# Two network layers: selective scan with routed adapters, then ALiBi attention

A Trainium2 kernel in raw Bass, and a series of changes to it. Each change is traced through the code, then its result is given.

The kernel issues one hand-written instruction stream per engine and orders them with named semaphores, with SBUF buffers at fixed offsets and the eight PSUM banks held as one tensor `ps`. In the selective scan TensorE broadcasts B and C rows into `B_BANK` and `C_BANK`, ScalarE copies the C row and computes decay factors, VectorE forms the driven input and runs the recurrence, GpSimd multiplies by C, and TensorE sums over the states. In attention, 8 groups of 4 heads pass through 36 steps each: `scores` and `maximum` run 48 steps ahead to find the row shift, `transposed_scores` and `ACT.Exp` fill four `prob` slots, and `weighted_values` accumulates into banks 6 and 7. `evacuate`, `back` and `normalise` then copy, transpose and scale each half on ScalarE, TensorE and VectorE. Counting semaphores such as `st_mm`, `exp_done`, `pv_done`, `ot_evac`, `ot_tr` and `ao_done` order these steps.

## The inputs

The reference program's inputs, by name, type and shape:

~~~text
L0_attn_x: float32 [1, 1024, 512]
L0_attn_A_log: float32 [512, 16]
L0_attn_D: float32 [512]
L0_attn_x_proj_w: float32 [48, 512]
L0_attn_dt_proj_w: float32 [512, 16]
L0_attn_dt_proj_b: float32 [512]
L0_ffn_base_W: float32 [512, 512]
L0_ffn_base_b: float32 [512]
L0_ffn_router_W: float32 [15, 512]
L0_ffn_router_b: float32 [15]
L0_ffn_A: float32 [8, 16, 512]
L0_ffn_B: float32 [8, 512, 16]
L0_ffn_expert_map: int32 [15]
L0_c: float32 [1, 512]
L0_wmod: float32 [512, 3072]
L1_attn_w_attn: float32 [512, 1536]
L1_attn_b_attn: float32 [1536]
L1_attn_w_proj: float32 [512, 512]
L1_attn_b_proj: float32 [512]
L1_ffn_w_gate: float32 [1376, 512]
L1_ffn_w_up: float32 [1376, 512]
L1_ffn_w_down: float32 [512, 1376]
L1_c: float32 [1, 512]
L1_wmod: float32 [512, 3072]
~~~

## The kernel

This version passes the check below. Parts that the changes do not touch are left out, as marked.

~~~python
import math
from contextlib import ExitStack
import numpy as np
import concourse.bass as bass
from concourse import mybir
SQRT_HALF = 0.5 ** 0.5
P = 128
T, D = 1024, 512
NT, DC = T // P, D // P
HALF = 512
NS, RANK = 16, 16
E, R, NR = 8, 16, 15
NH, HD = 32, 16
GH = 4
NG = NH // GH
INTER = 1376
IC = (INTER + P - 1) // P
EPS = 1e-5
QK_ORDER = (0, 4, 1, 5, 2, 6, 3, 7)
QK_FIRST = 2
V_FIRST = 1
LEAD = 12
MAGIC = 12582912.0
LOW = -3e38
ATT_K = 96
ATT_R = 3
ATT_A = 24
ATT_S = ATT_K + ATT_A
ATT_ALL = ATT_S + ATT_R
PARTS_Q = (0, 0, 1, 1, 0, 2)
PARTS_K = (0, 1, 0, 1, 2, 0)
# ... lines 32 to 35 left out
ALU = mybir.AluOpType
ACT = mybir.ActivationFunctionType
AX = mybir.AxisListType.X
UNITS = (
# ... lines 40 to 43 left out
    ((1, 512, 512, 0),),
    ((2, 512, 512, 0),),
    ((3, 512, 512, 0),),
    ((4, 512, 512, 0),),
    ((5, 640, 384, 0), (7, 896, 128, 384)),
)
NU = len(UNITS)
FU = NU * GH
U_A = 3
SUNITS = tuple(u for i in range(NT) for u in
               [(None, i, kb) for kb in range(i // 4 * 4, i + 1)] + [(j, i, 0) for j in range(GH) if i >= 4])
SU = len(SUNITS)
assert SU == FU
S_ALL = NG * SU
S_PRO = SU + LEAD
T_AT = 4
S_RING, S_POS, T_POS = [], [], []
for n_ in range(S_ALL + 1):
    if (n_ % SU == T_AT and n_ > SU) or n_ == S_ALL:
# ... lines 63 to 67 left out
C_BANK, B_BANK, DA_BANK = 4, 5, 6
def program(nc, a, out):
    ctx = ExitStack()
    with ctx:
        KB = 1024
        base = 16512
        def at(name, kb, shape, dt=F32, off=0):
            return nc.alloc_sbuf_tensor_at(name, shape, dt, offset=base + int(kb * KB) + off)
        x_tok = at("x_tok", 0, [P, NT, D])
# ... lines 77 to 81 left out
        def tiny(name, shape, dt=F32):
            n = int(np.prod(shape[1:])) * (2 if dt == BF16 else 4)
            t = nc.alloc_sbuf_tensor_at(name, shape, dt, offset=base + small[0])
            small[0] += (n + 31) // 32 * 32
            assert small[0] <= 30 * KB
            return t
# ... lines 88 to 107 left out
        F_AT, H_AT, WP_AT, G_AT = 32, 80, 96, 104
# ... lines 109 to 111 left out
        OT = at("OT", F_AT + 43, [P, T])
        hT = at("hT", H_AT, [P, DC, T])
        AO = at("AO", H_AT, [P, NT, D])
# ... lines 115 to 119 left out
        dtw = at("dtw", G_AT + 8, [RANK, D], off=2304 + 2048 + 1024)
        wattn = at("wattn", G_AT + 16, [P, DC, 3 * D])
        dtT = at("dtT", G_AT + 40, [P, DC, T])
        uT = at("uT", G_AT + 56, [P, DC, T])
        RG = G_AT + 72
        sp_log = at("sp_log", RG, [P, DC, HALF])
        sp_exp = at("sp_exp", RG + 8, [P, DC, HALF])
        sp_w = at("sp_w", RG + 16, [P, DC, HALF])
        dBx = at("dBx", RG + 8, [P, DC, HALF])
        hs = at("hs", RG, [P, DC, HALF])
        hC = at("hC", RG + 16, [P, DC, HALF])
        C_sb = at("C_sb", RG + 24, [P, 2, HALF])
        dtin = at("dtin", RG + 24, [RANK, T])
        BCs = at("BCs", WP_AT + 4, [96, T], BF16)
        zb = at("zb", WP_AT + 6, [P, HALF], BF16)
        mid = at("mid", 16, [2 * NS, T], BF16)
        bcf = at("bcf", WP_AT, [2 * NS, T])
        lgt = at("lgt", RG, [P, NT, NR])
        prb = at("prb", RG + 1, [P, NT, NR])
# ... lines 139 to 156 left out
        V = at("V", G_AT + 70, [P, NT, NH, 32])
# ... lines 158 to 166 left out
        AOT = at("AOT", G_AT, [P, DC, T])
# ... lines 168 to 177 left out
        ps = ctx.enter_context(nc.psum_tensor("ps", [P, 8, HALF], F32))
        parts_dram = nc.dram_tensor("parts_dram", (3, 2 * D, T), BF16, kind="Internal").ap()
        sems = {}
        def sem(name):
            if name not in sems:
                sems[name] = ctx.enter_context(nc.semaphore(name))
            return sems[name]
        for n in ("in_c in_x in_id in_misc in_l0 in_lf in_attn in_proj in_gate in_up in_down wd_p0 wd_p1 wd_p2 wd_r0 wd_r1 in_att "
                  "c_exp c_silu mod_acc mod_prod mod_mm mod_done mod_rest negA setup "
                  "ln_ve ln_rstd ln_norm ln_tr ln_hT "
                  "xp_mm xp_dt xp_bc dt_mm sp_e sp_w sp_act sp_lo sp_dve sp_free "
                  "b_mm c_mm c_evac da_done dbx_done scan_done st_done hc_done sum_done y_done ym yt "
                  "x0 ar_mm r_soft r_exp hw_done hw_tr hw_evac f0_mm f0_y x1 x1pre bias0 "
                  "qk_mm qk_evac qk_split v_mm v_done "
                  "s_mm m_done r_part rec_done r_rdy rt_mm rt_evac st_mm exp_done pv_done ot_evac ot_tr ao_done v_ones "
                  "aot_tr aot_evac pj_mm pj_y x2 x2pre bias1 "
                  "g_mm f_exp f_sgn f_y0 f_out dn_mm dn_y0 dn_sgn dn_y dn_done out_dma dchain pchain achain").split():
            sem(n)
        in_wm = [[sem(f"in_wm{l}{k}") for k in range(DC)] for l in range(2)]
        qk_wr = [sem(f"qk_wr{i}") for i in range(3)]
        stk = [sem(f"stk{i}") for i in range(3)]
        rrow = [sem(f"rrow{i}") for i in range(3)]
        S = sems
        block = ctx.enter_context(nc.Block())
        def half(h):
            return slice(h * HALF, (h + 1) * HALF)
        def tile(t):
            return slice(t * P, (t + 1) * P)
        def s_steps(t, k):
            return max(0, S_PRO * ((t - V_FIRST) * DC + k + 1) // ((NT - V_FIRST) * DC))
        def scan_turns(eng, body):
            for h in range(2):
                body(h, 0, h == 0, False)
                with eng.Fori(1, NS // 2 - 1) as m:
                    body(h, m, False, False)
                body(h, NS // 2 - 1, False, True)
        def M_of(i):
            return min(P, INTER - (i % IC) * P)
        @block.sync
        def _(sp):
            def load(dst, src, s):
                sp.dma_start(dst, src).then_inc(s, 16)
# ... lines 220 to 246 left out
            def load_rows(s):
                for j in range(GH):
                    load(stack[s][ATT_K:ATT_S, 0, j, :].bitcast(U16), a["qconst"], S["in_att"])
                    load(stack[s][ATT_S:ATT_ALL, 1, j, :].bitcast(U16), a["kones"], S["in_att"])
# ... lines 251 to 278 left out
            def load_shift(g):
                sp.wait_ge(S["rt_evac"], g + 1)
                for r in range(3):
                    load(stack[g % 3][ATT_S + r:ATT_S + r + 1, 0, :, :]
                         .rearrange("o h (i c) -> o (h i) c", c=P), r3[:, r, :], rrow[g % 3])
# ... lines 284 to 287 left out
            for g in range(NG):
                if g + 1 < NG:
                    load_shift(g + 1)
                sp.wait_ge(S["st_mm"], FU * (g + 1))
                if g + 3 < NG:
                    load_stack(g + 3)
            load(wu[:], a["wu"].rearrange("(k p) n -> p k n", p=P), S["in_up"])
            sp.wait_ge(S["pv_done"], NG * NU)
            sp.wait_ge(S["ao_done"], 2 * NG)
            load(wd[:, 0:IC - 1, :], a["wd"][0:(IC - 1) * P, :].rearrange("(k p) n -> p k n", p=P), S["in_down"])
            load(wd[0:INTER - (IC - 1) * P, IC - 1, :], a["wd"][(IC - 1) * P:INTER, :], S["in_down"])
# ... lines 299 to 303 left out
        def _(pool):
            n = [0]
            def link(ins):
                n[0] += 1
                ins.then_inc(S["pchain"], 1)
                pool.wait_ge(S["pchain"], n[0])
# ... lines 310 to 313 left out
            def ln_rstd(l, h):
                pool.wait_ge(S["ln_ve"], 2 * l + h + 1)
                pool.tensor_tensor(rstd[:, 4 * h:4 * h + 4], veps[:, 4 * h:4 * h + 4], mhalf[:, 0:4], ALU.pow) \
                    .then_inc(S["ln_rstd"], 1)
            def pre_add(l, s, row):
                for t in range(NT):
                    pool.wait_ge(S["ln_norm"], NT * l + t + 1)
                    pool.tensor_tensor(x_tok[:, t, :], x_tok[:, t, :], row, ALU.add).then_inc(S[s], 1)
# ... lines 322 to 326 left out
                    for c_ in range(DC):
                        pool.wait_ge(S["sp_e"], DC * h + c_ + 1)
                        pool.tensor_tensor(uT[:, c_, half(h)], sp_exp[:, c_, :], uT[:, c_, half(h)], ALU.subtract) \
                            .then_inc(S["sp_lo"], 1)
                pool.wait_ge(S["sp_dve"], i + 1)
                link(pool.tensor_tensor(dtT[:, c, half(h)], dtT[:, c, half(h)], sp_log[:, c, :], ALU.add))
                pool.tensor_tensor(uT[:, c, half(h)], dtT[:, c, half(h)], hT[:, c, half(h)], ALU.mult) \
                    .then_inc(S["sp_free"], 1)
            pool.wait_ge(S["sp_free"], 2 * DC)
            def scan(h, m, first_, last):
                for o in range(2):
                    N = m * 2 + (16 * h + o)
                    pool.wait_ge(S["c_evac"], N + 1)
                    for c in range(DC):
                        pool.wait_ge(S["scan_done"], N * DC + (c + 1))
                        if not (first_ and o == 0):
                            pool.wait_ge(S["sum_done"], N * DC + (c - 3))
                        pool.tensor_tensor(hC[:, c, :], hs[:, c, :], C_sb[:, o, :], ALU.mult) \
                            .then_inc(S["hc_done"], 1)
            scan_turns(pool, scan)
            ln_rstd(1, 0)
            ln_rstd(1, 1)
            pool.wait_ge(S["bias0"], 16 * 5 + 1)
            pre_add(1, "x1pre", bbc[:])
            pool.wait_ge(S["mod_prod"], 2)
            link(pool.tensor_tensor(wmod[:, 0, :], wmod[:, 0, :], wmod[:, 1, :], ALU.add))
            pool.wait_ge(S["mod_prod"], DC)
            link(pool.tensor_tensor(wmod[:, 2, :], wmod[:, 2, :], wmod[:, 3, :], ALU.add))
            pool.tensor_tensor(wmod[:, 0, :], wmod[:, 0, :], wmod[:, 2, :], ALU.add).then_inc(S["mod_acc"], 1)
            ln_rstd(2, 0)
            ln_rstd(2, 1)
            pool.wait_ge(S["x1"], NT)
            pool.memset(V[:, :, :, HD:32], 1.0).then_inc(S["v_ones"], 1)
            pool.wait_ge(S["bias1"], 16 * 2 + 1)
            pre_add(2, "x2pre", bpc[:])
            ln_rstd(3, 0)
            ln_rstd(3, 1)
            for i in range(IC + 1):
                for part, k in ((0, i), (1, i - 1)):
                    if 0 <= k < IC:
                        M = M_of(k)
                        pool.wait_ge(S[f"wd_p{part}"], k + 1)
                        pool.tensor_tensor(wd[0:M, k, :], wd[0:M, k, :], wdp[0:M, part, k, :], ALU.subtract) \
                            .then_inc(S[f"wd_r{part}"], 1)
        @block.scalar
        def _(act):
            n = [0]
            def link(ins):
                n[0] += 1
                ins.then_inc(S["achain"], 1)
                act.wait_ge(S["achain"], n[0])
            A_ = act.activation
            act.preload_act_table_set("natural_log_exp_and_others")
            act.wait_ge(S["in_c"], 16)
            A_(ce[:], cc[:], ACT.Exp, scale=-1.0).then_inc(S["c_exp"], 1)
            def ln_out(l, layer, jshift, jscale, halves=(0, 1)):
                for h in halves:
                    act.wait_ge(S["ln_tr"], NT * l + 4 * h + 4)
                    if h == 0:
                        act.wait_ge(S["mod_done"], layer + 1)
                    for c in range(DC):
                        A_(hT[:, c, half(h)], ps[:, 4 * h + c, :], ACT.Identity,
                           scale=modc[:, layer, jscale, c:c + 1], bias=modc[:, layer, jshift, c:c + 1]) \
                            .then_inc(S["ln_hT"], 1)
            act.wait_ge(S["in_misc"], 16 * 6)
            A_(nA[:], nA[:], ACT.Exp).then_inc(S["negA"], 1)
            ln_out(0, 0, 0, 1)
            for h in range(2):
                for c in range(DC):
# ... lines 396 to 398 left out
                        act.wait_ge(S["sp_free"], c + 1)
                    link(A_(sp_log[:, c, :], ps[:, 4 * h + c, :], ACT.Abs, bias=dtb[:, c:c + 1]))
                    link(A_(sp_exp[:, c, :], sp_log[:, c, :], ACT.Exp, scale=-1.0))
                    A_(uT[:, c, half(h)], sp_exp[:, c, :], ACT.Square, scale=SQRT_HALF).then_inc(S["sp_e"], 1)
                for c in range(DC):
                    act.wait_ge(S["sp_w"], DC * h + c + 1)
                    A_(sp_log[:, c, :], sp_w[:, c, :], ACT.Ln).then_inc(S["sp_act"], 1)
            act.wait_ge(S["sp_free"], 2 * DC)
            act.wait_ge(S["negA"], 2)
            def scan(h, m, first_, last):
                for o in range(2):
                    N = m * 2 + (16 * h + o)
                    act.wait_ge(S["c_mm"], N + 1)
                    if not first_:
                        act.wait_ge(S["hc_done"], N * DC - 4)
                    A_(C_sb[:, o, :], ps[:, C_BANK, :], ACT.Copy).then_inc(S["c_evac"], 1)
                    for c in range(DC):
                        if not (first_ and o == 0 and c < 2):
                            act.wait_ge(S["scan_done"], N * DC + (c - 1))
                        A_(ps[:, DA_BANK + c % 2, :], dtT[:, c, half(h)], ACT.Exp,
                           scale=nA[:, bass.ds(m * 2 + (o + c * NS), 1)]).then_inc(S["da_done"], 1)
            scan_turns(act, scan)
            ln_out(1, 0, 3, 4)
            for k in range(DC):
                act.wait_ge(in_wm[1][k], 16)
                A_(wmod[:, k, :], wmod[:, k, :], ACT.Identity, scale=sc[:, 1, k:k + 1]).then_inc(S["mod_prod"], 1)
            act.wait_ge(S["r_soft"], 1)
            A_(prb[:], lgt[:], ACT.Exp).then_inc(S["r_exp"], 1)
            for b in range(2):
                act.wait_ge(S["hw_tr"], 4 * b + 4)
                A_(hwT[:, half(b)], ps[:, b, :], ACT.Copy).then_inc(S["hw_evac"], 1)
            ln_out(2, 1, 0, 1, (0,))
            for i in range(16):
# ... lines 432 to 437 left out
                A_(qkf[:, i % 2, :], ps[:, i % 4, :], ACT.Identity, bias=bqk[:, ob:ob + 1],
                   scale=1.0 / HD if ob < DC else 1.0).then_inc(S["qk_evac"], 1)
            def evacuate(g, b):
                act.wait_ge(S["pv_done"], g * NU + (U_A + 1 if b == 0 else NU))
                if g:
                    act.wait_ge(S["ot_tr"], 2 * (g - 1) + b + 1)
                A_(OT[:, half(b)], ps[:, 6 + b, :], ACT.Copy).then_inc(S["ot_evac"], 1)
            for F in range(NG * FU):
                g, f = F // FU, F % FU
                u, j = F // GH, F % GH
                act.wait_ge(S["st_mm"], F + 1)
                if j == 0 and u >= 4:
                    act.wait_ge(S["pv_done"], u - 3)
                A_(prob[:, u % 4, j, :], ps[:, 3 + F % 3, :], ACT.Exp).then_inc(S["exp_done"], 1)
                if g and f == 4:
                    evacuate(g - 1, 1)
                if f == 20:
                    evacuate(g, 0)
            evacuate(NG - 1, 1)
            for h in range(2):
                act.wait_ge(S["aot_tr"], 4 * h + 4)
                for c in range(DC):
                    A_(AOT[:, c, half(h)], ps[:, 4 * h + c, :], ACT.Copy).then_inc(S["aot_evac"], 1)
            ln_out(3, 1, 3, 4, (0,))
            for i in range(2 * IC):
                if i == 1:
                    ln_out(3, 1, 3, 4, (1,))
                ib, s = i % IC, i % 2
                M = min(P, INTER - ib * P)
                for part in range(3):
                    k = i - part
                    if 0 <= k < IC:
                        if part == 0 and k == 0:
                            act.wait_ge(S["in_down"], 32)
                        if part:
                            act.wait_ge(S[f"wd_r{part - 1}"], k + 1)
                        A_(wdp[0:M_of(k), part, k, :], wd[0:M_of(k), k, :], ACT.Copy).then_inc(S[f"wd_p{part}"], 1)
                act.wait_ge(S["g_mm"], i + 1)
                if i >= 2:
                    act.wait_ge(S["f_y0"], i - 1)
                link(A_(f_e[0:M, s, :], ps[0:M, 2 * s, :], ACT.Exp, scale=-1.0))
                link(A_(f_e[0:M, s, :], f_e[0:M, s, :], ACT.Ln, bias=1.0))
                A_(f_e[0:M, s, :], f_e[0:M, s, :], ACT.Exp, scale=-1.0).then_inc(S["f_exp"], 1)
                act.wait_ge(S["f_y0"], i + 1)
                if i >= 2:
                    act.wait_ge(S["f_out"], i - 1)
                A_(f_s[0:M, s, :], f_y[0:M, s, :], ACT.Sign).then_inc(S["f_sgn"], 1)
            for t in range(NT):
                act.wait_ge(S["dn_y0"], t + 1)
                if t >= 2:
                    act.wait_ge(S["dn_y"], t - 1)
                A_(f_s[:, t % 2, :], f_y[:, t % 2, :], ACT.Sign).then_inc(S["dn_sgn"], 1)
        @block.tensor
        def _(pe):
            mm = pe.matmul
            def ln_transpose(l, h):
                for t in range(4 * h, 4 * h + 4):
                    pe.wait_ge(S["ln_norm"], NT * l + t + 1)
                    for c in range(DC):
                        ins = pe.transpose(ps[:, 4 * h + c, (t % 4) * P:(t % 4 + 1) * P],
                                           xn[:, t % 2, c * P:(c + 1) * P], identf[:])
                    ins.then_inc(S["ln_tr"], 1)
            def modulations(layer, cols, rows, bank):
                pe.wait_ge(S["mod_acc"], layer + 1)
                for j in cols:
                    for c in range(DC):
                        ins = mm(ps[:, bank, j * DC + c:j * DC + c + 1], wmod[:, 0, j * D + c * P:j * D + (c + 1) * P],
                           ones[:, 0:1], start=True, stop=True)
                for r, j in enumerate(rows):
                    ins = mm(ps[:, bank + 1 + r, :], ones[:], wmod[:, 0, j * D:(j + 1) * D], start=True, stop=True)
                ins.then_inc(S["mod_mm"], 1)
# ... lines 509 to 520 left out
                pe.wait_ge(S["xp_dt"], h + 1)
                for c in range(DC):
                    mm(ps[:, 4 * h + c, :], dtw[:, c * P:(c + 1) * P], dtin[:, half(h)], start=True, stop=True) \
                        .then_inc(S["dt_mm"], 1)
            pe.wait_ge(S["sp_dve"], 2)
            pe.wait_ge(S["sp_e"], 2)
            modulations(0, (2, 3, 4), (5,), 0)
            def broadcast(h, n, guarded):
                if guarded:
                    pe.wait_ge(S["dbx_done"], n * DC + 16 * h * DC)
                mm(ps[:, B_BANK, :], sel[:, bass.ds(n, 1)].to_broadcast([96, P]), BCs[:, half(h)],
                   start=True, stop=True).then_inc(S["b_mm"], 1)
                if guarded:
                    pe.wait_ge(S["c_evac"], n + 16 * h)
                mm(ps[:, C_BANK, :], sel[:, bass.ds(n + NS, 1)].to_broadcast([96, P]), BCs[:, half(h)],
                   start=True, stop=True).then_inc(S["c_mm"], 1)
            def scan(h, m, first_, last):
                if isinstance(m, int) and m == 0:
                    if h == 0:
                        pe.wait_ge(S["in_misc"], 16 * 6)
                        pe.wait_ge(S["xp_bc"], 2)
                        pe.wait_ge(S["sp_dve"], 2 * DC)
                        pe.wait_ge(S["sp_act"], 2 * DC)
                        pe.wait_ge(S["mod_rest"], 1)
                    else:
                        pe.wait_ge(S["x0"], 4)
                    for c in range(DC):
                        mm(ps[:, c, :], zb[:, 0:P], zb[:], start=True, stop=False, skip_group_check=True)
                    broadcast(h, 0, h > 0)
                for o in range(2):
                    N = m * 2 + (16 * h + o)
                    for c in range(DC):
                        if c == 1 and not (last and o == 1):
                            broadcast(h, m * 2 + (1 + o), True)
                        pe.wait_ge(S["hc_done"], N * DC + (c + 1))
                        mm(ps[:, c, :], identf[:], hC[:, c, :], start=False, stop=False,
                           skip_group_check=True).then_inc(S["sum_done"], 1)
                if last:
                    for c in range(DC):
                        ins = mm(ps[:, c, :], zb[:, 0:P], zb[:], start=False, stop=True, skip_group_check=True)
                    ins.then_inc(S["y_done"], 1)
                    pe.wait_ge(S["ym"], 4 * h + 4)
                    for t in range(4):
                        for c in range(DC):
                            ins = pe.transpose(ps[:, t, c * P:(c + 1) * P],
                                               dtT[:, c, (4 * h + t) * P:(4 * h + t + 1) * P], identf[:])
                        ins.then_inc(S["yt"], 1)
            scan_turns(pe, scan)
            pe.wait_ge(S["x0"], NT)
# ... lines 570 to 578 left out
            def base_out(t):
                for k in range(DC):
                    mm(ps[:, 4 + t % 4, :], hT[:, k, tile(t)], wbase[:, k, :], start=(k == 0), stop=False)
            def lora_out(t):
                mm(ps[:, 4 + t % 4, :], hwT[:, tile(t)], wlb[:], start=False, stop=True).then_inc(S["f0_mm"], 1)
# ... lines 584 to 612 left out
            def ring_free(pos):
                if pos >= 3:
                    what, k = S_RING[pos - 3]
                    if what == "S":
                        pe.wait_ge(S["m_done"], k + 1)
                    else:
                        pe.wait_ge(S["rt_evac"], k + 1)
            def shift_transpose(g):
                ring_free(T_POS[g])
                pe.wait_ge(S["r_rdy"], g + 1)
                pe.transpose(ps[0:GH * NT, T_POS[g] % 3, 0:P], rr[:], identf[:]).then_inc(S["rt_mm"], 1)
            def scores(n):
                g, (j, i, kb) = n // SU, SUNITS[n % SU]
                if n % SU == T_AT and g:
                    shift_transpose(g - 1)
                if n % SU == 0:
                    pe.wait_ge(stk[g % 3], 16 * 26 * (g // 3 + 1))
                    if g == 2:
                        pe.wait_ge(S["in_att"], 16 * (1 + 3 * 2 * GH))
                ring_free(S_POS[n])
                bank = S_POS[n] % 3
                qk = stack[g % 3]
                if j is None:
                    for j_ in range(GH):
                        ins = mm(ps[:, bank, tile(j_)], qk[0:ATT_S, 0, j_, tile(i)], qk[0:ATT_S, 1, j_, tile(kb)],
                                 start=True, stop=kb < i)
                        if kb == i:
                            ins = mm(ps[:, bank, tile(j_)], negm[:], identb[:], start=False, stop=True)
                else:
                    ins = mm(ps[:, bank, :], qk[0:ATT_S, 0, j, tile(i)], qk[0:ATT_S, 1, j, 0:HALF], start=True, stop=True)
                ins.then_inc(S["s_mm"], 1)
            def transposed_scores(F):
                g, u, j = F // FU, F // GH % NU, F % GH
                if F % FU == 0:
                    pe.wait_ge(rrow[g % 3], 16 * 3 * (g // 3 + 1))
                if F >= 3:
                    pe.wait_ge(S["exp_done"], F - 2)
                bank = 3 + F % 3
                qk = stack[g % 3]
                for kb, q0, w, col in UNITS[u]:
                    diag = q0 == kb * P
                    ins = mm(ps[:, bank, col:col + w], qk[0:ATT_ALL, 1, j, tile(kb)], qk[0:ATT_ALL, 0, j, q0:q0 + w],
                             start=True, stop=not diag)
                    if diag:
                        ins = mm(ps[:, bank, col:col + P], identb[:], negm[:], start=False, stop=True)
                ins.then_inc(S["st_mm"], 1)
            def weighted_values(U, piece):
                g, u = U // NU, U % NU
                if piece == 0:
                    if u == 0 and g:
                        pe.wait_ge(S["ao_done"], 2 * g - 1)
                    if u == 2 and g:
                        pe.wait_ge(S["ao_done"], 2 * g)
                    pe.wait_ge(S["exp_done"], GH * (U + 1))
                kb, q0, w, col = UNITS[u][piece]
                b = q0 // HALF
                for j in range(GH):
                    ins = mm(ps[32 * j:32 * j + 32, 6 + b, q0 % HALF:q0 % HALF + w],
                             V[:, kb, g * GH + j, :], prob[:, U % 4, j, col:col + w],
                             start=(kb == 0), stop=(u == NU - 1 or (u == U_A and b == 0)), skip_group_check=True)
                if piece == len(UNITS[u]) - 1:
                    ins.then_inc(S["pv_done"], 1)
            def back(g, b):
                pe.wait_ge(S["ot_evac"], 2 * g + b + 1)
                for t in range(4):
                    ins = pe.transpose(ps[:, 6 + b, tile(t)], OT[:, (4 * b + t) * P:(4 * b + t + 1) * P], identf[:])
                ins.then_inc(S["ot_tr"], 1)
            pe.wait_ge(S["qk_evac"], 16)
            pe.wait_ge(S["in_att"], 16 * (1 + 2 * 2 * GH))
            n = 0
            for t in range(NT):
# ... lines 684 to 688 left out
                    if k == DC - 1:
                        ins.then_inc(S["v_mm"], 1)
                    while n < s_steps(t, k):
                        scores(n)
                        n += 1
            pe.wait_ge(S["v_done"], NT)
            pe.wait_ge(S["v_ones"], 1)
            for F in range(NG * FU):
                g, f = F // FU, F % FU
                U, j = F // GH - 1, F % GH
                if F + S_PRO < S_ALL:
                    scores(F + S_PRO)
                if F + S_PRO == S_ALL + T_AT:
                    shift_transpose(NG - 1)
                transposed_scores(F)
                if U >= 0 and 0 <= j - 2 < len(UNITS[U % NU]):
                    weighted_values(U, j - 2)
                if g and f == 8:
                    back(g - 1, 1)
                if f == 24:
                    back(g, 0)
            for piece in range(len(UNITS[NU - 1])):
                weighted_values(NG * NU - 1, piece)
            back(NG - 1, 1)
            pe.wait_ge(S["ao_done"], 2 * NG)
            for h in range(2):
                for t in range(4 * h, 4 * h + 4):
                    for c in range(DC):
                        ins = pe.transpose(ps[:, 4 * h + c, (t % 4) * P:(t % 4 + 1) * P], AO[:, t, c * P:(c + 1) * P],
                                           identf[:])
                    ins.then_inc(S["aot_tr"], 1)
            pe.wait_ge(S["in_proj"], 16)
            for t in range(NT):
                pe.wait_ge(S["aot_evac"], 4 if t < 4 else 8)
                for k in range(DC):
                    ins = mm(ps[:, t, :], AOT[:, k, tile(t)], wproj[:, k, :], start=(k == 0), stop=(k == DC - 1))
# ... lines 725 to 729 left out
            for i in range(2 * IC):
# ... lines 731 to 734 left out
                M = M_of(i)
# ... lines 736 to 744 left out
            for t in range(NT):
# ... lines 746 to 748 left out
                for k in range(IC):
                    M = M_of(k)
# ... lines 751 to 755 left out
        def _(v):
            n = [0]
            def link(ins):
                n[0] += 1
                ins.then_inc(S["dchain"], 1)
                v.wait_ge(S["dchain"], n[0])
            ts, tt, stt = v.tensor_scalar, v.tensor_tensor, v.scalar_tensor_tensor
            def ln_stats(tiles):
                for t in tiles:
                    v.bn_stats(stats[:, t, :], x_tok[:, t, :]).then_inc(S["dchain"], 1)
                    n[0] += 1
            def ln_var(h):
                v.wait_ge(S["dchain"], n[0])
                for t in range(4 * h, 4 * h + 4):
                    v.bn_aggr(mv[:, t, :], stats[:, t, :]).then_inc(S["dchain"], 1)
                    n[0] += 1
                v.wait_ge(S["dchain"], n[0])
                ts(veps[:, 4 * h:4 * h + 4], mv[:, 4 * h:4 * h + 4, 1], EPS, None, ALU.add).then_inc(S["ln_ve"], 1)
            def ln_norm(l, h):
                v.wait_ge(S["ln_rstd"], 2 * l + h + 1)
                for t in range(4 * h, 4 * h + 4):
                    if not (l == 0 and t < 2):
                        v.wait_ge(S["ln_tr"], NT * l + t - 1)
                    ts(xn[:, t % 2, :], x_tok[:, t, :], mv[:, t, 0:1], rstd[:, t:t + 1], ALU.subtract, ALU.mult) \
                        .then_inc(S["ln_norm"], 1)
# ... lines 781 to 789 left out
            def gate(dst, src, tmp):
                link(ts(tmp, src, 0.0, 2.0, ALU.is_ge, ALU.mult))
                link(stt(dst, tmp, 1.0, src, ALU.subtract, ALU.mult))
                link(ts(dst, dst, 0.25, None, ALU.max))
                link(stt(dst, tmp, 1.0, dst, ALU.subtract, ALU.mult))
# ... lines 795 to 810 left out
            for h in range(2):
                v.wait_ge(S["xp_mm"], h + 1)
                link(v.tensor_copy(dtin[:, half(h)], ps[0:RANK, 4 * h, :]))
                v.tensor_copy(bcf[:, half(h)], ps[32:64, 4 * h, :]).then_inc(S["xp_dt"], 1)
            v.wait_ge(S["negA"], 1)
            v.wait_ge(S["in_misc"], 16 * 6)
            link(ts(bqk[:, 0:4], bqk[:, 0:4], 1.0 / HD, None, ALU.mult))
            ts(nA[:], nA[:], -1.0, None, ALU.mult).then_inc(S["negA"], 1)
            def split_bc(h):
# ... lines 820 to 825 left out
                link(tt(b, b, m_, ALU.subtract))
                v.tensor_copy(BCs[64:96, half(h)], b).then_inc(S["xp_bc"], 1)
            for h in range(2):
                for c in range(DC):
# ... lines 830 to 842 left out
            gate(gb0[:], ps[:, 1, :], wrk[:])
            link(v.tensor_copy(modt[:, 0, :], modc[:, 0, 2, :]))
            gate(modc[:, 0, 2, :], modt[:, 0, :], modt[:, 1, :])
            ts(modc[:, 0, 4, :], modc[:, 0, 4, :], 1.0, None, ALU.add).then_inc(S["mod_rest"], 1)
            v.wait_ge(S["sp_free"], 2 * DC)
            v.wait_ge(S["setup"], 3)
            def scan(h, m, first_, last):
                def driven(o, c):
                    N = m * 2 + (16 * h + o)
                    v.wait_ge(S["b_mm"], N + 1)
                    if not (first_ and o == 0):
                        v.wait_ge(S["scan_done"], N * DC + (c - 3))
                    tt(dBx[:, c, :], uT[:, c, half(h)], ps[:, B_BANK, :], ALU.mult).then_inc(S["dbx_done"], 1)
                def keep_state(o, c):
                    v.wait_ge(S["scan_done"], m * 2 * DC + ((16 * h + o) * DC + c + 1))
                    v.tensor_copy(state[:, bass.ds(m * 2 + (o + c * NS), 1)], hs[:, c, HALF - 1:HALF]) \
                        .then_inc(S["st_done"], 1)
                if isinstance(m, int) and m == 0:
                    driven(0, 0)
                before = None
                for o in range(2):
                    N = m * 2 + (16 * h + o)
                    for c in range(DC):
                        if not (last and o == 1 and c == DC - 1):
                            driven(o + (c + 1) // DC, (c + 1) % DC)
                        v.wait_ge(S["da_done"], N * DC + (c + 1))
                        v.wait_ge(S["dbx_done"], N * DC + (c + 1))
                        if not (first_ and o == 0):
                            v.wait_ge(S["hc_done"], N * DC + (c - 3))
                        init = 0.0 if h == 0 else state[:, bass.ds(m * 2 + (o + c * NS), 1)]
                        v.tensor_tensor_scan(hs[:, c, :], ps[:, DA_BANK + c % 2, :], dBx[:, c, :], init,
                                             ALU.mult, ALU.add).then_inc(S["scan_done"], 1)
                        if before and h == 0:
                            keep_state(*before)
                        before = (o, c)
                if h == 0:
                    keep_state(*before)
                if last:
                    v.wait_ge(S["y_done"], h + 1)
                    for c in range(DC):
                        link(stt(dtT[:, c, half(h)], hT[:, c, half(h)], Dp[:, c:c + 1], ps[:, c, :], ALU.mult, ALU.add))
                        ts(dtT[:, c, half(h)], dtT[:, c, half(h)], modc[:, 0, 2, c:c + 1], None, ALU.mult) \
                            .then_inc(S["ym"], 1)
                    for t in range(4):
                        v.wait_ge(S["yt"], 4 * h + t + 1)
                        tt(x_tok[:, 4 * h + t, :], x_tok[:, 4 * h + t, :], ps[:, t, :], ALU.add).then_inc(S["x0"], 1)
                    for t in range(4 * h, 4 * h + 4):
                        v.wait_ge(S["x0"], t + 1)
                        ln_stats((t,))
                    ln_var(h)
                    if h == 0:
                        v.wait_ge(S["st_done"], DC * NS)
            scan_turns(v, scan)
            v.wait_ge(S["x0"], NT)
# ... lines 897 to 943 left out
            def gated(mmsem, ysem, xsem, presem, bank, g, halfway=None):
                for t in range(NT + 2):
                    if t == NT // 2 and halfway:
                        halfway()
                    if t < NT:
                        v.wait_ge(S[mmsem], t + 1)
                        if t >= 2:
                            v.wait_ge(S[xsem], t - 1)
                        tt(yst[:, t % 2, :], ps[:, bank(t), :], g[:], ALU.mult).then_inc(S[ysem], 1)
                    if 1 <= t <= NT:
                        v.wait_ge(S[ysem], t)
                        v.wait_ge(S[presem], t)
                        tt(x_tok[:, t - 1, :], x_tok[:, t - 1, :], yst[:, (t - 1) % 2, :], ALU.add) \
                            .then_inc(S[xsem], 1)
                    if t >= 2:
                        v.wait_ge(S[xsem], t - 1)
                        ln_stats((t - 2,))
                        if t - 2 in (NT // 2 - 1, NT - 1):
                            ln_var((t - 2) // 4)
# ... lines 963 to 987 left out
            def value(t):
                v.wait_ge(S["v_mm"], t + 1)
                tt(V[:, t, :, 0:HD], ps[:, 4 + t % 4, :].rearrange("p (h d) -> p h d", d=HD),
                   vbc[:].rearrange("p (h d) -> p h d", d=HD), ALU.add).then_inc(S["v_done"], 1)
            def maximum(n):
                j, i, kb = SUNITS[n % SU]
                bank = S_POS[n] % 3
                if n % SU == 0 and n:
                    v.wait_ge(S["r_rdy"], n // SU)
                v.wait_ge(S["s_mm"], n + 1)
                if j is None:
                    v.reduce_max(mrow[:, kb, :, i], ps[:, bank, :].rearrange("p (j c) -> p j c", c=P), AX) \
                        .then_inc(S["m_done"], 1)
                else:
                    v.reduce_max(mrow[:, 0, j, i:i + 1], ps[:, bank, :], AX).then_inc(S["m_done"], 1)
                g = n // SU
                if n % SU == SU - 1:
                    v.wait_ge(S["m_done"], n + 1)
                    if g:
                        v.wait_ge(S["rt_mm"], g)
                    v.tensor_reduce(rr[:], mrow[:].rearrange("p k j i -> p (j i) k"), AX, ALU.max, negate=True) \
                        .then_inc(S["r_rdy"], 1)
                if g and n % SU == T_AT - 1:
                    split_shift(g - 1)
            def split_shift(g):
                v.wait_ge(S["rt_mm"], g + 1)
                if g:
                    v.wait_ge(rrow[(g - 1) % 3], 16 * 3 * ((g - 1) // 3 + 1))
                pr = ps[0:GH * NT, T_POS[g] % 3, 0:P]
                v.tensor_copy(r3[:, 0, :], pr).then_inc(S["r_part"], 1)
                v.wait_ge(S["r_part"], g * 3 + 1)
                tt(rd[:], pr, r3[:, 0, :], ALU.subtract).then_inc(S["r_part"], 1)
                v.wait_ge(S["r_part"], g * 3 + 2)
                v.tensor_copy(r3[:, 1, :], rd[:]).then_inc(S["r_part"], 1)
                v.wait_ge(S["r_part"], g * 3 + 3)
                tt(r3[:, 2, :], rd[:], r3[:, 1, :], ALU.subtract).then_inc(S["rt_evac"], 1)
            def normalise(g, b):
                v.wait_ge(S["ot_tr"], g * 2 + (b + 1))
                o = ps[:, 6 + b, :].rearrange("p (t j d) -> p t j d", t=4, d=32)
                v.reciprocal(rec[:, b, :, :], o[:, :, :, HD]).then_inc(S["rec_done"], 1)
                v.wait_ge(S["rec_done"], g * 2 + (b + 1))
                tt(AO[:, 4 * b:4 * b + 4, g * (GH * HD):(g + 1) * (GH * HD)].rearrange("p t (j d) -> p t j d", d=HD),
                   o[:, :, :, 0:HD], rec[:, b, :, :].unsqueeze(3).to_broadcast([P, 4, GH, HD]), ALU.mult) \
                    .then_inc(S["ao_done"], 1)
            for i in range(3):
                v.wait_ge(qk_wr[i], 16 * 3 * len(range(i, 16, 3)))
            n_ = 0
            for t in range(NT):
# ... lines 1036 to 1041 left out
                maximum(n_)
                n_ += 1
            value(NT - 1)
            for F in range(NG * FU):
                g, f = F // FU, F % FU
                if F + S_PRO < S_ALL:
                    maximum(F + S_PRO)
                if F + S_PRO == S_ALL + T_AT:
                    split_shift(NG - 1)
                if g and f == 11:
                    normalise(g - 1, 1)
                if f == 27:
                    normalise(g, 0)
            normalise(NG - 1, 1)
            gated("pj_mm", "pj_y", "x2", "x2pre", lambda t: t, ga1)
            ln_norm(3, 0)
            ln_norm(3, 1)
            def trunc(y, s, M, sgn_sem, sgn_count, dst):
                link(ts(f_a[0:M, s, :].bitcast(I32), y.bitcast(I32), 0x7FFFFFFF, None, ALU.bitwise_and))
                link(ts(f_m[0:M, s, :], f_a[0:M, s, :], MAGIC, None, ALU.add))
                link(stt(f_a[0:M, s, :], f_m[0:M, s, :], MAGIC, f_a[0:M, s, :], ALU.subtract, ALU.subtract))
                link(stt(f_m[0:M, s, :], f_a[0:M, s, :], 0.0, f_m[0:M, s, :], ALU.is_gt, ALU.subtract))
                v.wait_ge(sgn_sem, sgn_count)
                return stt(dst, f_m[0:M, s, :], MAGIC, f_s[0:M, s, :], ALU.add, ALU.mult)
            for i in range(2 * IC):
                h, ib, s = i // IC, i % IC, i % 2
                M = M_of(i)
# ... lines 1069 to 1074 left out
                v.wait_ge(S["f_y0"], i + 1)
                trunc(f_y[0:M, s, :], s, M, S["f_sgn"], i + 1, inter[0:M, ib, half(h)]).then_inc(S["f_out"], 1)
            for t in range(NT):
                s = t % 2
# ... lines 1079 to 1086 left out
def bf16_bits(x):
    b = np.ascontiguousarray(x, dtype=np.float32).view(np.uint32)
    return ((b + 0x7FFF + ((b >> 16) & 1)) >> 16).astype(np.uint16)
def bf16_value(b):
    return (b.astype(np.uint32) << 16).view(np.float32)
def alibi_slopes():
    cp2 = 2 ** math.floor(math.log2(NH))
    b = 2 ** (-2 ** (-(math.log2(cp2) - 3)))
    return (b ** np.arange(1, cp2 + 1, dtype=np.float32)).astype(np.float32)
def constants():
    def three(x):
        h = bf16_bits(x)
        m = bf16_bits(x - bf16_value(h))
        return h, m, bf16_bits(x - bf16_value(h) - bf16_value(m))
# ... lines 1101 to 1109 left out
    return {
        "ident": np.eye(P, dtype=np.float32), "identb": bf16_bits(np.eye(P)),
        "sel": bf16_bits(np.tile(np.eye(2 * NS), (3, 1))),
        "negm": bf16_bits(np.where(p[:, None] > p[None, :], -1e38, 0.0)),
        "qconst": bf16_bits(qconst), "kones": bf16_bits(np.ones((ATT_R, T))), "alibi": alibi,
        "lower": np.tile(np.tril(np.ones((NR, NR), np.float32), -1)[None], (P, 1, 1)),
        "eidx": np.tile(np.arange(E, dtype=np.float32)[None, :, None], (P, 1, NR)),
    }
def kernel(**inp):
# ... lines 1119 to 1128 left out
    arrays = dict(
# ... lines 1130 to 1133 left out
        D=cols(g["L0_attn_D"]), dt_b=cols(g["L0_attn_dt_proj_b"]),
# ... lines 1135 to 1145 left out
    aps = {k: nc.dram_tensor(f"in_{k}", x.shape, mybir.dt.from_np(x.dtype), kind="ExternalInput").ap()
           for k, x in arrays.items()}
    out = nc.dram_tensor("out_x", (T, D), F32, kind="ExternalOutput").ap()
# ... lines 1149 to 1152 left out
~~~

## The check

Each version is built for the chip and then run in the instruction-level simulator with its race detector on. The run must end, and the outputs must be finite and agree with the reference within bounds. A version can fail by a data race (a PSUM bank conflict among them), a semaphore race, a deadlock, NaN or inf, wrong values, a read of memory that it has not written, or a refusal by the build. The simulator fills memory that was never written with NaN and refuses most reads of bytes that still belong to an earlier tile.

## Change 1, to the kernel above

~~~diff
--- before.py
+++ after.py
@@ -50,6 +50,9 @@
 NU = len(UNITS)
 FU = NU * GH
 U_A = 3
+MASKS = tuple(sum(q0 == kb * P for kb, q0, w, col in unit) for unit in UNITS)
+M_ALL = sum(MASKS)
+PV_LAG = 2
 SUNITS = tuple(u for i in range(NT) for u in
                [(None, i, kb) for kb in range(i // 4 * 4, i + 1)] + [(j, i, 0) for j in range(GH) if i >= 4])
 SU = len(SUNITS)
@@ -189,7 +192,7 @@
                   "b_mm c_mm c_evac da_done dbx_done scan_done st_done hc_done sum_done y_done ym yt "
                   "x0 ar_mm r_soft r_exp hw_done hw_tr hw_evac f0_mm f0_y x1 x1pre bias0 "
                   "qk_mm qk_evac qk_split v_mm v_done "
-                  "s_mm m_done r_part rec_done r_rdy rt_mm rt_evac st_mm exp_done pv_done ot_evac ot_tr ao_done v_ones "
+                  "s_mm m_done r_part rec_done r_rdy rt_mm rt_evac st_mm exp_done masked pv_done ot_evac ot_tr ao_done v_ones "
                   "aot_tr aot_evac pj_mm pj_y x2 x2pre bias1 "
                   "g_mm f_exp f_sgn f_y0 f_out dn_mm dn_y0 dn_sgn dn_y dn_done out_dma dchain pchain achain").split():
             sem(n)
@@ -359,6 +362,15 @@
             pool.memset(V[:, :, :, HD:32], 1.0).then_inc(S["v_ones"], 1)
             pool.wait_ge(S["bias1"], 16 * 2 + 1)
             pre_add(2, "x2pre", bpc[:])
+            zero = pool.to_reg(0.0)
+            for U in range(NG * NU):
+                if MASKS[U % NU]:
+                    pool.wait_ge(S["exp_done"], GH * (U + 1))
+                for kb, q0, w, col in UNITS[U % NU]:
+                    if q0 == kb * P:
+                        triangle = prob[:, U % 4, :, col:col + P]
+                        pool.affine_select(triangle, triangle, [[0, GH], [1, P]], ALU.is_ge, zero,
+                                           base=0, channel_multiplier=-1).then_inc(S["masked"], 1)
             ln_rstd(3, 0)
             ln_rstd(3, 1)
             for i in range(IC + 1):
@@ -449,9 +461,9 @@
                 if j == 0 and u >= 4:
                     act.wait_ge(S["pv_done"], u - 3)
                 A_(prob[:, u % 4, j, :], ps[:, 3 + F % 3, :], ACT.Exp).then_inc(S["exp_done"], 1)
-                if g and f == 4:
+                if g and f == 8:
                     evacuate(g - 1, 1)
-                if f == 20:
+                if f == 24:
                     evacuate(g, 0)
             evacuate(NG - 1, 1)
             for h in range(2):
@@ -650,11 +662,8 @@
                 bank = 3 + F % 3
                 qk = stack[g % 3]
                 for kb, q0, w, col in UNITS[u]:
-                    diag = q0 == kb * P
                     ins = mm(ps[:, bank, col:col + w], qk[0:ATT_ALL, 1, j, tile(kb)], qk[0:ATT_ALL, 0, j, q0:q0 + w],
-                             start=True, stop=not diag)
-                    if diag:
-                        ins = mm(ps[:, bank, col:col + P], identb[:], negm[:], start=False, stop=True)
+                             start=True, stop=True)
                 ins.then_inc(S["st_mm"], 1)
             def weighted_values(U, piece):
                 g, u = U // NU, U % NU
@@ -663,7 +672,7 @@
                         pe.wait_ge(S["ao_done"], 2 * g - 1)
                     if u == 2 and g:
                         pe.wait_ge(S["ao_done"], 2 * g)
-                    pe.wait_ge(S["exp_done"], GH * (U + 1))
+                    pe.wait_ge(S["masked" if MASKS[u] else "exp_done"], (U // NU * M_ALL + sum(MASKS[0:u + 1])) if MASKS[u] else GH * (U + 1))
                 kb, q0, w, col = UNITS[u][piece]
                 b = q0 // HALF
                 for j in range(GH):
@@ -695,7 +704,7 @@
             pe.wait_ge(S["v_ones"], 1)
             for F in range(NG * FU):
                 g, f = F // FU, F % FU
-                U, j = F // GH - 1, F % GH
+                U, j = F // GH - PV_LAG, F % GH
                 if F + S_PRO < S_ALL:
                     scores(F + S_PRO)
                 if F + S_PRO == S_ALL + T_AT:
@@ -703,12 +712,13 @@
                 transposed_scores(F)
                 if U >= 0 and 0 <= j - 2 < len(UNITS[U % NU]):
                     weighted_values(U, j - 2)
-                if g and f == 8:
+                if g and f == 12:
                     back(g - 1, 1)
-                if f == 24:
+                if f == 28:
                     back(g, 0)
-            for piece in range(len(UNITS[NU - 1])):
-                weighted_values(NG * NU - 1, piece)
+            for U in range(NG * NU - PV_LAG, NG * NU):
+                for piece in range(len(UNITS[U % NU])):
+                    weighted_values(U, piece)
             back(NG - 1, 1)
             pe.wait_ge(S["ao_done"], 2 * NG)
             for h in range(2):
@@ -1048,9 +1058,9 @@
                     maximum(F + S_PRO)
                 if F + S_PRO == S_ALL + T_AT:
                     split_shift(NG - 1)
-                if g and f == 11:
+                if g and f == 15:
                     normalise(g - 1, 1)
-                if f == 27:
+                if f == 31:
                     normalise(g, 0)
             normalise(NG - 1, 1)
             gated("pj_mm", "pj_y", "x2", "x2pre", lambda t: t, ga1)
~~~

The causal mask of the transposed scores moves from a `negm` matmul to a GpSimd `affine_select` on `prob` after the exponential, and `weighted_values`, `evacuate`, `back` and `normalise` run one unit later. Two things are to be checked: whether each `masked` wait covers every diagonal block that `weighted_values` reads, and whether the later steps and the four `prob` slots leave no cycle of waits.

`masked` rises once per block with `q0 == kb * P`, in the order of `U`. The wait `U // NU * M_ALL + sum(MASKS[0:u + 1])` is that running count through unit `u`, so each diagonal block is covered. TensorE issues unit `U` from step 4U + 10; the Exp that refills its slot, at step 4U + 16, waits for `pv_done` U + 1. No wait points forward.

The values entering the exponential are a third matter. The shift rows come from `maximum`, whose scores still receive `negm`, so query row q is shifted by its maximum over keys up to q. The transposed diagonal block now reaches `ACT.Exp` with its later keys unmasked.

An ALiBi term formed by contraction rows is linear in key position, and the first slope of `alibi_slopes` is 2**-0.25, or 0.84. Key 127 gains about 107 over key 0 for query 0, while float32 exp overflows near 88.7. Head 0 comes at `F = 0`, from bank 3, and yields infinity. `affine_select` would overwrite those entries before any matmul, so no matmul would read them; the check refuses infinity all the same.

Verdict: it produces NaN or inf.

Result: the version produced NaN or inf.

~~~text
NonfiniteError: dt.float32@ps_set+1536:[[4096, 128], [1, 512]]_acted has 237 nonfinite elements, 0.36163330078125%
~~~

## Change 2, to the kernel above

This one passes the check and is taken as given; a later change starts from it.

~~~diff
--- before.py
+++ after.py
@@ -186,7 +186,7 @@
                   "c_exp c_silu mod_acc mod_prod mod_mm mod_done mod_rest negA setup "
                   "ln_ve ln_rstd ln_norm ln_tr ln_hT "
                   "xp_mm xp_dt xp_bc dt_mm sp_e sp_w sp_act sp_lo sp_dve sp_free "
-                  "b_mm c_mm c_evac da_done dbx_done scan_done st_done hc_done sum_done y_done ym yt "
+                  "b_mm c_mm c_evac b_evac da_done dbx_done dbx3_done scan_done st_done hc_done sum_done y_done ym yt "
                   "x0 ar_mm r_soft r_exp hw_done hw_tr hw_evac f0_mm f0_y x1 x1pre bias0 "
                   "qk_mm qk_evac qk_split v_mm v_done "
                   "s_mm m_done r_part rec_done r_rdy rt_mm rt_evac st_mm exp_done pv_done ot_evac ot_tr ao_done v_ones "
~~~

## Change 3, to the kernel above

~~~diff
--- before.py
+++ after.py
@@ -449,9 +449,9 @@
                 if j == 0 and u >= 4:
                     act.wait_ge(S["pv_done"], u - 3)
                 A_(prob[:, u % 4, j, :], ps[:, 3 + F % 3, :], ACT.Exp).then_inc(S["exp_done"], 1)
-                if g and f == 4:
+                if g and f == 8:
                     evacuate(g - 1, 1)
-                if f == 20:
+                if f == 24:
                     evacuate(g, 0)
             evacuate(NG - 1, 1)
             for h in range(2):
~~~

ScalarE's two `evacuate` calls in the attention loop move four steps later, to `f == 8` and `f == 24`, while `back` and `normalise` keep their steps. Two things are to be checked: whether everything ScalarE waits for before each `evacuate` is issued by TensorE ahead of the `back` that waits on `ot_evac`, and whether `weighted_values` leaves bank `6 + b` untouched until `OT` is filled.

In step 8 TensorE issues `transposed_scores(F)` and then `back(g - 1, 1)`, which waits for `ot_evac` 2g. ScalarE's Exp of that step needs `st_mm` F + 1 from that same call. `evacuate(g - 1, 1)` needs `pv_done` 9g, raised by unit 8 in step 3, and `ot_tr` 2g - 2 from the group before. In step 24 `evacuate(g, 0)` needs `pv_done` 9g + 4, raised by step 19, and `ot_tr` 2g - 1. All stand ahead of the `back` in TensorE's stream, so no circle closes.

Units 4 to 8 have `q0` of at least 512, so `weighted_values` next writes bank 6 in the following group, behind the `ao_done` of `normalise(g, 0)`, which follows `back` and `ot_evac`. For bank 7, unit 2 waits for `ao_done` 2g. Unit 0, in step 6, follows TensorE's waits for Exps through step 3 at most (`exp_done` F - 2 in step 6); the former copy came after that Exp, so the move takes no order from it.

Verdict: it passes the check.

Result: the version passed the check.

## Change 4, on top of change 2

~~~diff
--- before.py
+++ after.py
@@ -126,6 +126,8 @@
         sp_exp = at("sp_exp", RG + 8, [P, DC, HALF])
         sp_w = at("sp_w", RG + 16, [P, DC, HALF])
         dBx = at("dBx", RG + 8, [P, DC, HALF])
+        dB3 = [dBx[:, DC - 1, :], at("dB3", RG + 28, [P, HALF])[:]]
+        B_sb = at("B_sb", 30, [P, HALF])
         hs = at("hs", RG, [P, DC, HALF])
         hC = at("hC", RG + 16, [P, DC, HALF])
         C_sb = at("C_sb", RG + 24, [P, 2, HALF])
@@ -333,7 +335,14 @@
                 pool.tensor_tensor(uT[:, c, half(h)], dtT[:, c, half(h)], hT[:, c, half(h)], ALU.mult) \
                     .then_inc(S["sp_free"], 1)
             pool.wait_ge(S["sp_free"], 2 * DC)
+            def driven(h, N, o):
+                pool.wait_ge(S["b_evac"], N + 1)
+                pool.tensor_tensor(dB3[o], uT[:, DC - 1, half(h)], B_sb[:], ALU.mult).then_inc(S["dbx3_done"], 1)
             def scan(h, m, first_, last):
+                if isinstance(m, int) and m == 0:
+                    if h:
+                        pool.wait_ge(S["scan_done"], 16 * DC)
+                    driven(h, 16 * h, 0)
                 for o in range(2):
                     N = m * 2 + (16 * h + o)
                     pool.wait_ge(S["c_evac"], N + 1)
@@ -343,6 +352,8 @@
                             pool.wait_ge(S["sum_done"], N * DC + (c - 3))
                         pool.tensor_tensor(hC[:, c, :], hs[:, c, :], C_sb[:, o, :], ALU.mult) \
                             .then_inc(S["hc_done"], 1)
+                        if c == 1 and not (last and o == 1):
+                            driven(h, N + 1, 1 - o)
             scan_turns(pool, scan)
             ln_rstd(1, 0)
             ln_rstd(1, 1)
@@ -405,7 +416,14 @@
                     A_(sp_log[:, c, :], sp_w[:, c, :], ACT.Ln).then_inc(S["sp_act"], 1)
             act.wait_ge(S["sp_free"], 2 * DC)
             act.wait_ge(S["negA"], 2)
+            def copy_b(N, read):
+                act.wait_ge(S["b_mm"], N + 1)
+                if read:
+                    act.wait_ge(S["dbx3_done"], N)
+                A_(B_sb[:], ps[:, B_BANK, :], ACT.Copy).then_inc(S["b_evac"], 1)
             def scan(h, m, first_, last):
+                if isinstance(m, int) and m == 0:
+                    copy_b(16 * h, h > 0)
                 for o in range(2):
                     N = m * 2 + (16 * h + o)
                     act.wait_ge(S["c_mm"], N + 1)
@@ -417,6 +435,8 @@
                             act.wait_ge(S["scan_done"], N * DC + (c - 1))
                         A_(ps[:, DA_BANK + c % 2, :], dtT[:, c, half(h)], ACT.Exp,
                            scale=nA[:, bass.ds(m * 2 + (o + c * NS), 1)]).then_inc(S["da_done"], 1)
+                        if c == 2 and not (last and o == 1):
+                            copy_b(N + 1, True)
             scan_turns(act, scan)
             ln_out(1, 0, 3, 4)
             for k in range(DC):
@@ -527,7 +547,8 @@
             modulations(0, (2, 3, 4), (5,), 0)
             def broadcast(h, n, guarded):
                 if guarded:
-                    pe.wait_ge(S["dbx_done"], n * DC + 16 * h * DC)
+                    pe.wait_ge(S["dbx_done"], n * (DC - 1) + 16 * h * (DC - 1))
+                    pe.wait_ge(S["b_evac"], n + 16 * h)
                 mm(ps[:, B_BANK, :], sel[:, bass.ds(n, 1)].to_broadcast([96, P]), BCs[:, half(h)],
                    start=True, stop=True).then_inc(S["b_mm"], 1)
                 if guarded:
@@ -863,14 +884,20 @@
                 for o in range(2):
                     N = m * 2 + (16 * h + o)
                     for c in range(DC):
-                        if not (last and o == 1 and c == DC - 1):
-                            driven(o + (c + 1) // DC, (c + 1) % DC)
+                        if c < DC - 2:
+                            driven(o, c + 1)
+                        elif c == DC - 1 and not (last and o == 1):
+                            driven(o + 1, 0)
                         v.wait_ge(S["da_done"], N * DC + (c + 1))
-                        v.wait_ge(S["dbx_done"], N * DC + (c + 1))
+                        if c < DC - 1:
+                            v.wait_ge(S["dbx_done"], N * (DC - 1) + (c + 1))
+                        else:
+                            v.wait_ge(S["dbx3_done"], N + 1)
                         if not (first_ and o == 0):
                             v.wait_ge(S["hc_done"], N * DC + (c - 3))
                         init = 0.0 if h == 0 else state[:, bass.ds(m * 2 + (o + c * NS), 1)]
-                        v.tensor_tensor_scan(hs[:, c, :], ps[:, DA_BANK + c % 2, :], dBx[:, c, :], init,
+                        v.tensor_tensor_scan(hs[:, c, :], ps[:, DA_BANK + c % 2, :],
+                                             dBx[:, c, :] if c < DC - 1 else dB3[o], init,
                                              ALU.mult, ALU.add).then_inc(S["scan_done"], 1)
                         if before and h == 0:
                             keep_state(*before)
~~~

ScalarE now copies `B_BANK` into `B_sb`, from which GpSimd computes the last chunk's product into two alternating `dB3` buffers, while VectorE keeps the other three chunks. Two things are to be checked: whether VectorE's `driven` and ScalarE's `copy_b` are kept from accessing `B_BANK` at the same time, and whether `B_sb` and each `dB3` buffer are rewritten only after their last reader has finished.

In the first scan step `broadcast(0, 0, False)` raises `b_mm` to 1. ScalarE's `copy_b(0, False)` waits for that and reads `ps[:, B_BANK, :]`, bank 5, on all 128 partitions. VectorE's `driven(0, 0)` and, at `c == 0`, `driven(0, 1)` wait for the same `b_mm` 1 and read the same bank; `first_ and o == 0` skips their `scan_done` wait.

VectorE's first wait on ScalarE's scan work, `da_done` 1, comes after both products. ScalarE's first wait on VectorE's scan work, `scan_done` 1 at `c == 2`, comes after the copy. Nothing orders the readers. The Trainium skill's page "PSUM — Partial Sum Buffer" states that two engines on one bank and quadrant at once collide, two reads included, and that colliding reads return wrong data.

The buffers themselves are guarded. `copy_b(N + 1, True)` waits for `dbx3_done` N + 1, GpSimd's last read of `B_sb`. GpSimd's `driven(h, N + 1, 1 - o)` follows its wait for `scan_done` 4N + 2, past step N - 1's scan of that `dB3` buffer. The collision in `B_BANK` remains.

Verdict: it fails with a data race.

Result: the version failed with a data race.

~~~text
PsumBankConflict: PSUM bank conflict (core 0): Activation READ(ps) and the earlier DVE READ(ps) both use PSUM bank 5, partitions 0-31, and nothing orders them: the earlier instruction is DVE instruction #114 and engine Activation is only synchronized with DVE instructions through #112. Two engines may not access one 2048-byte PSUM bank within the same 32-partition quadrant at the same time, reads included and whether or not their bytes overlap (here partitions 0-127 on DVE and 0-127 on Activation): the bank is one single-ported RAM per partition and the hardware does not arbitrate. On trn2 the NEFF runs to completion and NRT reports TRAINIUM_NC_ERROR_TYPE_PSUM_COLLISION (NRT_EXEC_COMPLETED_WITH_ERR, code 1004), a colliding read can return corrupted data and a colliding Activation or DVE write is mostly dropped; measured for every pairing of a PE write, an Activation read or write and a DVE read or write in one block, clean across quadrants and across banks. Order the two with a semaphore wait, or put them on different banks. (neuron-cc's scheduler fences such pairs, in a pass concourse does not run; Tile serializes the accesses to each PSUM bank.)
[cut]
~~~
